# Ordering of repeated Activation and Vector work on shared scratch buffers in a raw-Bass group-norm plus displaced 3x3 smoothing kernel

A Trainium2 kernel in raw Bass, reviewed for correctness before it was run.

## The reference

~~~python
import numpy as np
import jax
import jax.numpy as jnp
def _softmax(x, axis=-1):
    return jax.nn.softmax(x, axis=axis)
def _gelu(x):
    return jax.nn.gelu(x, approximate=True)
def _silu(x):
    return jax.nn.silu(x)
def _sigmoid(x):
    return jax.nn.sigmoid(x)
def _layernorm(x, axis=-1, eps=1e-5):
    m = jnp.mean(x, axis=axis, keepdims=True)
    v = jnp.var(x, axis=axis, keepdims=True)
    return (x - m) / jnp.sqrt(v + eps)
def _scatter_add(tgt, idx, src, axis=0):
    return tgt.at[idx].add(src)
def _segment_sum(src, seg, n):
    return jax.ops.segment_sum(src, seg, n)
kernel_name = 'mk_conv_preact_d1_conv_nchw768_4b3d23'
def setup_inputs(seed: int = 0):
    np.random.seed(seed)
    _w = jnp.asarray
    def _rec_inputs():
        import jax
        import jax.numpy as jnp
        _gk = jax.random.key(seed)
        x = -4.65e-05 + 0.9999 * jax.random.normal(jax.random.fold_in(_gk, 1), (16, 768, 64, 64), jnp.float32)
        return x
    x = _rec_inputs()
    def _L0_conv_setup():
        import jax, jax.numpy as jnp
        from jax import lax
        import numpy as np
        H = W = 64
        SCALE = 64.0
        STRIDE = 16
        CHAN_PER_POS = 16
        KSIZE = 3
        SIGMA = 0.5
        BATCH = 16
        def _init_offset_grid():
            offs = []
            n = 3
            for ih in range(-n, n + 1):
                for iw in range(-n, n + 1):
                    if ih == 0 and iw == 0:
                        continue
                    offs.append([iw * STRIDE / SCALE, ih * STRIDE / SCALE])
            return np.array(offs, dtype=np.float32)
        def _displace(x, offset):
            B, C, h, w = x.shape
            F_off = offset.shape[0]
            bind = C // F_off
            off_px = offset * SCALE
            off_int = lax.stop_gradient(jnp.round(off_px))
            sub = off_px - off_int
            dx = jnp.repeat(off_int[:, 0].astype(jnp.int32), bind)
            dy = jnp.repeat(off_int[:, 1].astype(jnp.int32), bind)
            iy = jnp.arange(h)[None, :] - dy[:, None]
            ix = jnp.arange(w)[None, :] - dx[:, None]
            vy = (iy >= 0) & (iy < h)
            vx = (ix >= 0) & (ix < w)
            iyc = jnp.clip(iy, 0, h - 1)
            ixc = jnp.clip(ix, 0, w - 1)
            ch = jnp.arange(C)
            shifted = x[:, ch[:, None, None], iyc[:, :, None], ixc[:, None, :]]
            mask = (vy[:, :, None] & vx[:, None, :]).astype(x.dtype)
            shifted = shifted * mask[None]
            r = jnp.arange(KSIZE, dtype=x.dtype) - KSIZE // 2
            fx = r[None, :]
            fy = r[:, None]
            kx = fx[None] + sub[:, 0][:, None, None]
            ky = fy[None] + sub[:, 1][:, None, None]
            kern = jnp.exp(-(kx * kx + ky * ky) / (2.0 * SIGMA * SIGMA))
            kern = kern / kern.sum(axis=(1, 2), keepdims=True)
            kern_c = jnp.repeat(kern, bind, axis=0)
            out = lax.conv_general_dilated(shifted, kern_c[:, None, :, :], window_strides=(1, 1), padding='SAME', feature_group_count=C, dimension_numbers=('NCHW', 'OIHW', 'NCHW'))
            return out
        key = jax.random.key(seed)
        k1, k2 = jax.random.split(key)
        C = 48 * CHAN_PER_POS
        x = jax.random.normal(k1, (BATCH, C, H, W), dtype=jnp.float32)
        offset = jnp.asarray(_init_offset_grid()) + 0.01 * jax.random.normal(k2, (48, 2), dtype=jnp.float32)
        return {'x': x, 'offset': offset}
    _L0_conv_all = _L0_conv_setup()
    _L0_conv_in = {k: v for k, v in _L0_conv_all.items() if k in ('offset', )}
    del _L0_conv_all
    return {
        "x": x,
        "L0_conv_offset": _L0_conv_in["offset"],
    }
def reference(x, L0_conv_offset):
    import jax
    import jax.numpy as jnp
    def _L0_conv_ref(x, offset):
        import jax, jax.numpy as jnp
        from jax import lax
        import numpy as np
        H = W = 64
        SCALE = 64.0
        STRIDE = 16
        CHAN_PER_POS = 16
        KSIZE = 3
        SIGMA = 0.5
        BATCH = 16
        def _init_offset_grid():
            offs = []
            n = 3
            for ih in range(-n, n + 1):
                for iw in range(-n, n + 1):
                    if ih == 0 and iw == 0:
                        continue
                    offs.append([iw * STRIDE / SCALE, ih * STRIDE / SCALE])
            return np.array(offs, dtype=np.float32)
        def _displace(x, offset):
            B, C, h, w = x.shape
            F_off = offset.shape[0]
            bind = C // F_off
            off_px = offset * SCALE
            off_int = lax.stop_gradient(jnp.round(off_px))
            sub = off_px - off_int
            dx = jnp.repeat(off_int[:, 0].astype(jnp.int32), bind)
            dy = jnp.repeat(off_int[:, 1].astype(jnp.int32), bind)
            iy = jnp.arange(h)[None, :] - dy[:, None]
            ix = jnp.arange(w)[None, :] - dx[:, None]
            vy = (iy >= 0) & (iy < h)
            vx = (ix >= 0) & (ix < w)
            iyc = jnp.clip(iy, 0, h - 1)
            ixc = jnp.clip(ix, 0, w - 1)
            ch = jnp.arange(C)
            shifted = x[:, ch[:, None, None], iyc[:, :, None], ixc[:, None, :]]
            mask = (vy[:, :, None] & vx[:, None, :]).astype(x.dtype)
            shifted = shifted * mask[None]
            r = jnp.arange(KSIZE, dtype=x.dtype) - KSIZE // 2
            fx = r[None, :]
            fy = r[:, None]
            kx = fx[None] + sub[:, 0][:, None, None]
            ky = fy[None] + sub[:, 1][:, None, None]
            kern = jnp.exp(-(kx * kx + ky * ky) / (2.0 * SIGMA * SIGMA))
            kern = kern / kern.sum(axis=(1, 2), keepdims=True)
            kern_c = jnp.repeat(kern, bind, axis=0)
            out = lax.conv_general_dilated(shifted, kern_c[:, None, :, :], window_strides=(1, 1), padding='SAME', feature_group_count=C, dimension_numbers=('NCHW', 'OIHW', 'NCHW'))
            return out
        return _displace(x, offset)
    def _gn(v, G=32, eps=1e-5):
        B_, C_, H_, W_ = v.shape
        g = v.reshape(B_, G, C_ // G, H_, W_)
        m = jnp.mean(g, axis=(2, 3, 4), keepdims=True)
        s = jnp.var(g, axis=(2, 3, 4), keepdims=True)
        return ((g - m) / jnp.sqrt(s + eps)).reshape(v.shape)
    def _ln_c(v, eps=1e-6):
        m = jnp.mean(v, axis=1, keepdims=True)
        s = jnp.var(v, axis=1, keepdims=True)
        return (v - m) / jnp.sqrt(s + eps)
    def _ln_t(v, eps=1e-5):
        m = jnp.mean(v, axis=-1, keepdims=True)
        s = jnp.var(v, axis=-1, keepdims=True)
        return (v - m) / jnp.sqrt(s + eps)
    def _to_tokens(v):
        B_, C_, H_, W_ = v.shape
        return v.reshape(B_, C_, H_ * W_).transpose(0, 2, 1)
    def _from_tokens(t, like):
        B_, C_, H_, W_ = like.shape
        return t.transpose(0, 2, 1).reshape(B_, C_, H_, W_)
    x = x + _L0_conv_ref(_gn(x), L0_conv_offset)
    return x
_drawn_inputs = setup_inputs
def setup_inputs(seed=0):
    import zlib
    import numpy as np
    out = dict(_drawn_inputs(seed))
    spreads = {}
    factors = {}
    for name, (base, spread) in spreads.items():
        noise = np.random.default_rng([zlib.crc32(name.encode()), seed]).standard_normal(out[name].shape)
        drawn = base * np.exp(spread * noise) if base else spread * noise
        out[name] = jnp.asarray(drawn.astype(out[name].dtype))
    for name, factor in factors.items():
        out[name] = (out[name] * factor).astype(out[name].dtype)
    return out
~~~

## The kernel before

This version failed with a data race:

~~~text
RaceCondition: Single-core race (core 0)
WRITE(unused) without proper synchronization with prior op WRITE(unused) which is Activation instruction #3, but this WRITE is only synchronized with Activation instructions through #2.
Prior Instruction I-563 : ACT Activation wait:S[mean_ready]>=1 out=[dt.bfloat16@unused_set:[[4096, 128], [1, 4096]], dt.float32@squares_set:[[9, 128], [1, 1]]] in=[dt.float32@xs_set:[[36928, 128], [1, 4096]], dt.float32@neg_mean_set:[[3, 128], [1, 1]], 1, 0] func=ActivationFunctionType.Square  update:S[squares_ready]++1
Current Instruction I-564 : ACT Activation out=[dt.bfloat16@unused_set:[[4096, 128], [1, 4096]], dt.float32@squares_set+1:[[9, 128], [1, 1]]] in=[dt.float32@xs_set+4096:[[36928, 128], [1, 4096]], dt.float32@neg_mean_set:[[3, 128], [1, 1]], 1, 0] func=ActivationFunctionType.Square  update:S[squares_ready]++1
~~~

~~~python
import concourse.bass as bass
from concourse import mybir
from contextlib import ExitStack
def build(nc, x, offset, out):
    f32 = mybir.dt.float32
    i32 = mybir.dt.int32
    bf16 = mybir.dt.bfloat16
    ALU = mybir.AluOpType
    ACT = mybir.ActivationFunctionType
    P = 128
    BATCH, CHANNELS, H, W = x.shape
    PIX = H * W
    POSITIONS = offset.shape[0]
    TILE_CH = P // BATCH
    TILES = CHANNELS // TILE_CH
    TILES_PER_POSITION = CHANNELS // POSITIONS // TILE_CH
    GROUPS = 32
    GT = TILES // GROUPS
    GROUP_N = GT * TILE_CH * PIX
    SLOT_GROUPS = 3
    SLOTS = SLOT_GROUPS * GT
    ROUNDS = GROUPS // SLOT_GROUPS
    SCALE = 64.0
    EPS = 1e-5
    BANK = 512
    CHUNKS = PIX // BANK
    SIDES = [H, 52, 36, 20]
    LEAST = [0] + [H + 1 - s for s in SIDES[1:]]
    MOST = [a - 1 for a in LEAST[1:]] + [H]
    PAD = max(m + s - H for m, s in zip(MOST, SIDES))
    LEFT = PAD + 1
    PITCH = W + LEFT
    FRAME_ROWS = PAD + H + PAD + 2
    x_tiles = x.rearrange("b (j c) h w -> j b c (h w)", c=TILE_CH)
    out_tiles = out.rearrange("b (j c) h w -> j b c (h w)", c=TILE_CH)
    ctx = ExitStack()
    with ctx:
        def sb(name, shape, dt=f32):
            return ctx.enter_context(nc.sbuf_tensor(name, shape, dt))
        def pb(name, shape, dt=f32):
            return ctx.enter_context(nc.psum_tensor(name, shape, dt))
        def sem(name):
            return ctx.enter_context(nc.semaphore(name))
        xs = sb("xs", [P, SLOTS * PIX + W])
        frame = sb("frame", [P, FRAME_ROWS * PITCH])
        smooth = sb("smooth", [P, PIX])
        same_image = sb("same_image", [P, P])
        unused = sb("unused", [P, PIX], bf16)
        zeros = sb("zeros", [P, H])
        eps = sb("eps", [P, 1])
        neg_mean = sb("neg_mean", [P, SLOT_GROUPS])
        squares = sb("squares", [P, SLOTS])
        std = sb("std", [P, 1])
        var = sb("var", [P, 1])
        rstd0 = sb("rstd0", [P, 1])
        fix = sb("fix", [P, 2])
        rstd = sb("rstd", [P, 1])
        col_w = sb("col_w", [P, 3])
        side_w = sb("side_w", [P, POSITIONS, 2])
        base_w = sb("base_w", [P, POSITIONS, 3])
        table = sb("table", [P, POSITIONS, 4], i32)
        setup = smooth[:, 0:10 * 2 * POSITIONS].rearrange("p (n f a) -> p n f a", n=10, a=2)
        off = setup[:, 0]
        whole = setup[:, 1]
        rest = setup[:, 2]
        tmp = setup[:, 3]
        norm = setup[:, 4]
        kind = setup[:, 5]
        start = setup[:, 6]
        e = setup[:, 7:10]
        KIND, FROM, TO, EDGE = range(4)
        sum_ps = [pb(f"sum_ps{i}", [P, BANK]) for i in range(SLOT_GROUPS)]
        var_ps = pb("var_ps", [P, BANK])
        frame_v = frame[:, :].rearrange("p (r c) -> p r c", c=PITCH)
        frame_image = frame_v[:, PAD:PAD + H, LEFT:LEFT + W]
        loaded = [sem(f"loaded{s}") for s in range(SLOTS)]
        stored = [sem(f"stored{s}") for s in range(SLOTS)]
        offset_loaded = sem("offset_loaded")
        selector_step = sem("selector_step")
        selector_ready = sem("selector_ready")
        zeros_ready = sem("zeros_ready")
        exp_args_ready = sem("exp_args_ready")
        exps_ready = sem("exps_ready")
        setup_step = sem("setup_step")
        table_ready = sem("table_ready")
        sums_ready = sem("sums_ready")
        mean_ready = sem("mean_ready")
        squares_ready = sem("squares_ready")
        var_ready = sem("var_ready")
        std_ready = sem("std_ready")
        frame_copied = sem("frame_copied")
        frame_ready = sem("frame_ready")
        half_smooth = sem("half_smooth")
        smooth_ready = sem("smooth_ready")
        rstd_step = sem("rstd_step")
        col_w_ready = sem("col_w_ready")
        centre_added = sem("centre_added")
        above_added = sem("above_added")
        tile_done = sem("tile_done")
        block = ctx.enter_context(nc.Block())
        def slot_px(s, a=0, b=PIX):
            return xs[:, s * PIX + a:s * PIX + b]
        @block.sync
        def _(sp):
            sp.dma_start(off[:, :, :], offset.partition_broadcast(P)).then_inc(offset_loaded, 16)
            def load(tile, s):
                sp.dma_start(slot_px(s), x_tiles[tile]).then_inc(loaded[s], 16)
            def store(tile, s):
                sp.wait_ge(tile_done, tile + 1)
                sp.dma_start(out_tiles[tile], slot_px(s)).then_inc(stored[s], 16)
            def round_of(k, refills):
                for s in range(SLOTS):
                    store(k * SLOTS + s, s)
                    if 1 <= s <= refills:
                        sp.wait_ge(stored[s - 1], 16 * (k + 1))
                        load((k + 1) * SLOTS + s - 1, s - 1)
                if refills == SLOTS:
                    sp.wait_ge(stored[SLOTS - 1], 16 * (k + 1))
                    load((k + 1) * SLOTS + SLOTS - 1, SLOTS - 1)
            for s in range(SLOTS):
                load(s, s)
            with sp.Fori(0, ROUNDS - 1) as k:
                round_of(k, SLOTS)
            rest_tiles = TILES - ROUNDS * SLOTS
            round_of(ROUNDS - 1, rest_tiles)
            for s in range(rest_tiles):
                store(ROUNDS * SLOTS + s, s)
            for s in range(SLOTS):
                sp.wait_ge(stored[s], 16 * (ROUNDS + (s < rest_tiles)))
        @block.gpsimd
        def _(pool):
            nc.gpsimd.memset(zeros[:, :], 0.0)
            nc.gpsimd.memset(eps[:, :], EPS)
            nc.gpsimd.memset(frame[:, :], 0.0).then_inc(zeros_ready, 1)
            nc.gpsimd.memset(same_image[:, :], 1.0).then_inc(selector_step, 1)
            v = same_image[:, :].rearrange("p (b c) -> p b c", c=TILE_CH)
            pool.wait_ge(selector_step, 1)
            nc.gpsimd.affine_select(out=v, in_=v, compare_op=ALU.is_ge, fill=0.0, base=0,
                                    pattern=[[-TILE_CH, BATCH], [0, TILE_CH]],
                                    channel_multiplier=1).then_inc(selector_step, 1)
            pool.wait_ge(selector_step, 2)
            nc.gpsimd.affine_select(out=v, in_=v, compare_op=ALU.is_ge, fill=0.0, base=TILE_CH - 1,
                                    pattern=[[TILE_CH, BATCH], [0, TILE_CH]],
                                    channel_multiplier=-1).then_inc(selector_ready, 1)
        @block.tensor
        def _(pe):
            pe.wait_ge(selector_ready, 1)
            def sum_tile(b, i, k):
                s = b * GT + i
                pe.wait_ge(loaded[s], 16 * (k + 1))
                for c in range(CHUNKS):
                    last = nc.tensor.matmul(sum_ps[b][:, :], same_image[:, :],
                                            slot_px(s, c * BANK, (c + 1) * BANK),
                                            start=(i == 0 and c == 0), stop=(i == GT - 1 and c == CHUNKS - 1))
                if i == GT - 1:
                    last.then_inc(sums_ready, 1)
            def sum_squares(group, b):
                pe.wait_ge(squares_ready, GT * (group + 1))
                for i in range(GT):
                    s = b * GT + i
                    last = nc.tensor.matmul(var_ps[:, 0:1], same_image[:, :], squares[:, s:s + 1],
                                            start=(i == 0), stop=(i == GT - 1))
                last.then_inc(var_ready, 1)
            def group_of(k, b, first=False):
                sum_tile(b, 0, k)
                if not first:
                    sum_squares(k * SLOT_GROUPS + b - 1, (b - 1) % SLOT_GROUPS)
                for i in range(1, GT):
                    sum_tile(b, i, k)
            for b in range(SLOT_GROUPS):
                group_of(0, b, first=(b == 0))
            with pe.Fori(1, ROUNDS) as k:
                for b in range(SLOT_GROUPS):
                    group_of(k, b)
            left = GROUPS - ROUNDS * SLOT_GROUPS
            for b in range(left):
                group_of(ROUNDS, b)
            sum_squares(GROUPS - 1, left - 1)
        @block.scalar
        def _(act):
            act.wait_ge(exp_args_ready, 1)
            nc.scalar.activation(e[:, :, :, :], e[:, :, :, :], ACT.Exp, scale=-2.0).then_inc(exps_ready, 1)
            act.wait_ge(zeros_ready, 1)
            act.wait_ge(table_ready, 1)
            def mean(group, b):
                act.wait_ge(sums_ready, group + 1)
                nc.scalar.activation(sum_ps[b][:, :], sum_ps[b][:, :], ACT.Copy, scale=-1.0 / GROUP_N,
                                     accum_out=neg_mean[:, b:b + 1]).then_inc(mean_ready, 1)
            def square(b, i):
                s = b * GT + i
                nc.scalar.activation(unused[:, :], slot_px(s), ACT.Square, bias=neg_mean[:, b:b + 1],
                                     accum_out=squares[:, s:s + 1]).then_inc(squares_ready, 1)
            def fill_frame(group, b, i, first=False):
                tile = group * GT + i
                if not first:
                    act.wait_ge(smooth_ready, tile)
                nc.scalar.activation(frame_image, slot_px(b * GT + i).rearrange("p (r c) -> p r c", c=W),
                                     ACT.Identity, bias=neg_mean[:, b:b + 1]).then_inc(frame_copied, 1)
                position = tile // TILES_PER_POSITION
                edge = act.value_load(table[0:1, bass.ds(position, 1), EDGE:EDGE + 1],
                                      min_val=LEFT - 1, max_val=LEFT + W - 1)
                act.wait_ge(frame_copied, tile + 1)
                nc.scalar.activation(frame_v[:, PAD:PAD + H, bass.ds(edge, 1)],
                                     zeros[:, :].rearrange("p (r c) -> p r c", c=1),
                                     ACT.Copy).then_inc(frame_ready, 1)
            def deviation(group):
                act.wait_ge(var_ready, group + 1)
                nc.scalar.activation(std[:, :], var_ps[:, 0:1], ACT.Sqrt, bias=eps[:, :],
                                     scale=1.0 / GROUP_N).then_inc(std_ready, 1)
            def window(group, b, first=False, last=False):
                nb = (b + 1) % SLOT_GROUPS
                fill_frame(group, b, 0, first)
                deviation(group)
                fill_frame(group, b, 1)
                if not last:
                    mean(group + 1, nb)
                    act.wait_ge(mean_ready, group + 2)
                    square(nb, 0)
                    square(nb, 1)
                fill_frame(group, b, 2)
                if not last:
                    square(nb, 2)
            mean(0, 0)
            act.wait_ge(mean_ready, 1)
            for i in range(GT):
                square(0, i)
            for b in range(SLOT_GROUPS):
                window(b, b, first=(b == 0))
            with act.Fori(1, ROUNDS) as k:
                for b in range(SLOT_GROUPS):
                    window(k * SLOT_GROUPS + b, b)
            for g in range(ROUNDS * SLOT_GROUPS, GROUPS):
                window(g, g % SLOT_GROUPS, last=(g == GROUPS - 1))
        @block.vector
        def _(dve):
            steps = [0]
            def chained(ins):
                steps[0] += 1
                ins.then_inc(setup_step, 1)
                dve.wait_ge(setup_step, steps[0])
            V = nc.vector
            dve.wait_ge(offset_loaded, 16)
            FAR, ROUNDER = 1024.0, 1.5 * 2.0 ** 23
            chained(V.tensor_scalar(off[:, :, :], off[:, :, :], SCALE, FAR, ALU.mult, ALU.min))
            chained(V.tensor_scalar(off[:, :, :], off[:, :, :], -FAR, None, ALU.max))
            chained(V.tensor_scalar(whole[:, :, :], off[:, :, :], ROUNDER, None, ALU.add))
            chained(V.tensor_scalar(whole[:, :, :], whole[:, :, :], ROUNDER, None, ALU.subtract))
            chained(V.tensor_tensor(rest[:, :, :], off[:, :, :], whole[:, :, :], ALU.subtract))
            for k in range(3):
                chained(V.tensor_scalar(tmp[:, :, :], rest[:, :, :], float(k - 1), None, ALU.add))
                last = V.tensor_tensor(e[:, k], tmp[:, :, :], tmp[:, :, :], ALU.mult)
                if k < 2:
                    chained(last)
            last.then_inc(exp_args_ready, 1)
            chained(V.tensor_scalar(whole[:, :, :], whole[:, :, :], float(H), -float(H), ALU.min, ALU.max))
            size_d, below, shrink = tmp, norm, start
            chained(V.scalar_tensor_tensor(size_d[:, :, :], whole[:, :, :], -1.0, whole[:, :, :],
                                           ALU.mult, ALU.max))
            for n, least in enumerate(LEAST[1:]):
                step = float(SIDES[n] - SIDES[n + 1])
                to = kind if n == 0 else below
                chained(V.tensor_scalar(to[:, :, :], size_d[:, :, :], float(least), None, ALU.is_ge))
                if n == 0:
                    chained(V.tensor_scalar(shrink[:, :, :], to[:, :, :], step, None, ALU.mult))
                else:
                    chained(V.tensor_tensor(kind[:, :, :], kind[:, :, :], to[:, :, :], ALU.add))
                    chained(V.scalar_tensor_tensor(shrink[:, :, :], to[:, :, :], step, shrink[:, :, :],
                                                   ALU.mult, ALU.add))
            positive, window, edge = below, size_d, off
            chained(V.tensor_scalar(positive[:, :, :], whole[:, :, :], 0.0, None, ALU.is_gt))
            chained(V.tensor_tensor(start[:, :, :], shrink[:, :, :], positive[:, :, :], ALU.mult))
            chained(V.tensor_tensor(window[:, :, :], start[:, :, :], whole[:, :, :], ALU.subtract))
            chained(V.scalar_tensor_tensor(edge[:, :, :], positive[:, :, :], float(W + 1), whole[:, :, :],
                                           ALU.mult, ALU.subtract))
            chained(V.tensor_scalar(table[:, :, EDGE], edge[:, :, 0], float(LEFT - 1), None, ALU.add))
            chained(V.scalar_tensor_tensor(table[:, :, KIND], kind[:, :, 1], float(len(SIDES)),
                                           kind[:, :, 0], ALU.mult, ALU.add))
            chained(V.scalar_tensor_tensor(table[:, :, TO], start[:, :, 1], float(W), start[:, :, 0],
                                           ALU.mult, ALU.add))
            chained(V.scalar_tensor_tensor(edge[:, :, 1], window[:, :, 1], float(PITCH), window[:, :, 0],
                                           ALU.mult, ALU.add))
            V.tensor_scalar(table[:, :, FROM], edge[:, :, 1], float(PAD * PITCH + LEFT), None,
                            ALU.add).then_inc(table_ready, 1)
            dve.wait_ge(exps_ready, 1)
            chained(V.tensor_tensor(norm[:, :, :], e[:, 0], e[:, 1], ALU.add))
            chained(V.tensor_tensor(norm[:, :, :], norm[:, :, :], e[:, 2], ALU.add))
            chained(V.reciprocal(norm[:, :, :], norm[:, :, :]))
            chained(V.reciprocal(tmp[:, :, 0], e[:, 1, :, 0]))
            chained(V.tensor_tensor(side_w[:, :, 0], e[:, 0, :, 0], tmp[:, :, 0], ALU.mult))
            chained(V.tensor_tensor(side_w[:, :, 1], e[:, 2, :, 0], tmp[:, :, 0], ALU.mult))
            chained(V.tensor_tensor(tmp[:, :, 0], e[:, 1, :, 0], norm[:, :, 0], ALU.mult))
            chained(V.tensor_tensor(tmp[:, :, 0], tmp[:, :, 0], norm[:, :, 1], ALU.mult))
            for k in range(3):
                chained(V.tensor_tensor(base_w[:, :, k], e[:, k, :, 1], tmp[:, :, 0], ALU.mult))
            def reciprocal_std(group):
                dve.wait_ge(std_ready, group + 1)
                V.reciprocal(rstd0[:, :], std[:, :]).then_inc(rstd_step, 1)
                V.tensor_scalar(var[:, :], var_ps[:, 0:1], 1.0 / GROUP_N, EPS, ALU.mult,
                                ALU.add).then_inc(rstd_step, 1)
                dve.wait_ge(rstd_step, 5 * group + 2)
                V.tensor_scalar(fix[:, 0:1], var[:, :], rstd0[:, :], rstd0[:, :], ALU.mult,
                                ALU.mult).then_inc(rstd_step, 1)
                dve.wait_ge(rstd_step, 5 * group + 3)
                V.tensor_scalar(fix[:, 1:2], fix[:, 0:1], -0.5, 1.5, ALU.mult, ALU.add).then_inc(rstd_step, 1)
                dve.wait_ge(rstd_step, 5 * group + 4)
                V.tensor_tensor(rstd[:, :], fix[:, 1:2], rstd0[:, :], ALU.mult).then_inc(rstd_step, 1)
                dve.wait_ge(rstd_step, 5 * group + 5)
            def smooth_tile(rows, cols, group, i, tile, position, src, dst):
                def frame_window(shift):
                    v = frame[:, bass.ds(src + shift, rows * PITCH)]
                    return v.rearrange("p (r c) -> p r c", c=PITCH)[:, :, 0:cols]
                def x_window(a, b):
                    v = xs[:, bass.ds(dst + a * W, (b - a) * W)]
                    return v.rearrange("p (r c) -> p r c", c=W)[:, :, 0:cols]
                dve.wait_ge(frame_ready, tile + 1)
                sm = smooth[:, 0:rows * cols].rearrange("p (r c) -> p r c", c=cols)
                V.scalar_tensor_tensor(sm, frame_window(-1), side_w[:, bass.ds(position, 1), 0], frame_window(0),
                                       ALU.mult, ALU.add).then_inc(half_smooth, 1)
                dve.wait_ge(half_smooth, tile + 1)
                V.scalar_tensor_tensor(sm, frame_window(1), side_w[:, bass.ds(position, 1), 1], sm,
                                       ALU.mult, ALU.add).then_inc(smooth_ready, 1)
                if i == 0:
                    reciprocal_std(group)
                V.tensor_scalar(col_w[:, :], base_w[:, bass.ds(position, 1), :].rearrange("p a k -> p (a k)"),
                                rstd[:, :], None, ALU.mult).then_inc(col_w_ready, 1)
                dve.wait_ge(smooth_ready, tile + 1)
                dve.wait_ge(col_w_ready, tile + 1)
                V.scalar_tensor_tensor(x_window(0, rows), sm, col_w[:, 1:2], x_window(0, rows),
                                       ALU.mult, ALU.add).then_inc(centre_added, 1)
                dve.wait_ge(centre_added, tile + 1)
                V.scalar_tensor_tensor(x_window(1, rows), sm[:, 0:rows - 1], col_w[:, 0:1], x_window(1, rows),
                                       ALU.mult, ALU.add).then_inc(above_added, 1)
                dve.wait_ge(above_added, tile + 1)
                V.scalar_tensor_tensor(x_window(0, rows - 1), sm[:, 1:rows], col_w[:, 2:3], x_window(0, rows - 1),
                                       ALU.mult, ALU.add).then_inc(tile_done, 1)
            def choose(kind_of, low, high, emit):
                if high - low == 1:
                    emit(low)
                    return
                middle = (low + high) // 2
                with dve.If(kind_of < middle):
                    choose(kind_of, low, middle, emit)
                with dve.Else():
                    choose(kind_of, middle, high, emit)
            with dve.Fori(0, GROUPS) as g:
                base = (g % SLOT_GROUPS) * (GT * PIX)
                for i in range(GT):
                    tile = g * GT + i
                    position = tile // TILES_PER_POSITION
                    def entry(n, top):
                        return dve.value_load(table[0:1, bass.ds(position, 1), n:n + 1], min_val=0, max_val=top)
                    kind_of = entry(KIND, len(SIDES) ** 2 - 1)
                    src = entry(FROM, FRAME_ROWS * PITCH)
                    dst = entry(TO, (H - SIDES[-1]) * (W + 1))
                    def emit(code):
                        ky, kx = divmod(code, len(SIDES))
                        rows, cols = SIDES[ky], SIDES[kx]
                        most = (PAD + MOST[ky]) * PITCH + LEFT + MOST[kx]
                        smooth_tile(rows, cols, g, i, tile, position,
                                    src.with_bounds(min_val=1, max_val=most),
                                    (base + i * PIX + dst).with_bounds(min_val=0, max_val=(SLOTS - 1) * PIX + (H - rows) * W + W - cols))
                    choose(kind_of, 0, len(SIDES) ** 2, emit)
def kernel(x, L0_conv_offset):
    import numpy as np
    import concourse.bacc as bacc
    from concourse.bass_utils import run_bass_kernel_spmd
    nc = bacc.Bacc("TRN2", target_bir_lowering=False, num_devices=1)
    arrays = {"x_dram": np.ascontiguousarray(x), "offset_dram": np.ascontiguousarray(L0_conv_offset)}
    aps = [nc.dram_tensor(name, a.shape, mybir.dt.from_np(a.dtype), kind="ExternalInput").ap()
           for name, a in arrays.items()]
    out = nc.dram_tensor("out_dram", x.shape, mybir.dt.float32, kind="ExternalOutput").ap()
    build(nc, *aps, out)
    r = run_bass_kernel_spmd(nc, [arrays], core_ids=[0])
    return r.results[0]["out_dram"]
~~~

## The change

The kernel normalises each group of 24 channels, shifts channels by a per-position offset, smooths them with a 3x3 Gaussian and adds the result to x in place, streaming 96 tiles through nine SBUF slots. This change makes every Square on the Activation engine wait for the previous one, so that the shared `unused` output is written by one instruction at a time. On the Vector engine each tile now waits for the previous tile's last instruction before it reuses `smooth`, `col_w` and the other small buffers. The end of setup gives `tile_done` its first count, and the stores' thresholds move up by one to match.

~~~diff
--- before.py
+++ after.py
@@ -105,9 +105,9 @@
             sp.dma_start(off[:, :, :], offset.partition_broadcast(P)).then_inc(offset_loaded, 16)
             def load(tile, s):
                 sp.dma_start(slot_px(s), x_tiles[tile]).then_inc(loaded[s], 16)
             def store(tile, s):
-                sp.wait_ge(tile_done, tile + 1)
+                sp.wait_ge(tile_done, tile + 2)
                 sp.dma_start(out_tiles[tile], slot_px(s)).then_inc(stored[s], 16)
             def round_of(k, refills):
                 for s in range(SLOTS):
                     store(k * SLOTS + s, s)
@@ -185,10 +185,12 @@
             def mean(group, b):
                 act.wait_ge(sums_ready, group + 1)
                 nc.scalar.activation(sum_ps[b][:, :], sum_ps[b][:, :], ACT.Copy, scale=-1.0 / GROUP_N,
                                      accum_out=neg_mean[:, b:b + 1]).then_inc(mean_ready, 1)
-            def square(b, i):
+            def square(group, b, i, first=False):
                 s = b * GT + i
+                if not first:
+                    act.wait_ge(squares_ready, group * GT + i)
                 nc.scalar.activation(unused[:, :], slot_px(s), ACT.Square, bias=neg_mean[:, b:b + 1],
                                      accum_out=squares[:, s:s + 1]).then_inc(squares_ready, 1)
             def fill_frame(group, b, i, first=False):
                 tile = group * GT + i
@@ -214,17 +216,17 @@
                 fill_frame(group, b, 1)
                 if not last:
                     mean(group + 1, nb)
                     act.wait_ge(mean_ready, group + 2)
-                    square(nb, 0)
-                    square(nb, 1)
+                    square(group + 1, nb, 0)
+                    square(group + 1, nb, 1)
                 fill_frame(group, b, 2)
                 if not last:
-                    square(nb, 2)
+                    square(group + 1, nb, 2)
             mean(0, 0)
             act.wait_ge(mean_ready, 1)
             for i in range(GT):
-                square(0, i)
+                square(0, 0, i, first=(i == 0))
             for b in range(SLOT_GROUPS):
                 window(b, b, first=(b == 0))
             with act.Fori(1, ROUNDS) as k:
                 for b in range(SLOT_GROUPS):
@@ -290,9 +292,10 @@
             chained(V.tensor_tensor(side_w[:, :, 1], e[:, 2, :, 0], tmp[:, :, 0], ALU.mult))
             chained(V.tensor_tensor(tmp[:, :, 0], e[:, 1, :, 0], norm[:, :, 0], ALU.mult))
             chained(V.tensor_tensor(tmp[:, :, 0], tmp[:, :, 0], norm[:, :, 1], ALU.mult))
             for k in range(3):
-                chained(V.tensor_tensor(base_w[:, :, k], e[:, k, :, 1], tmp[:, :, 0], ALU.mult))
+                last = V.tensor_tensor(base_w[:, :, k], e[:, k, :, 1], tmp[:, :, 0], ALU.mult)
+            last.then_inc(tile_done, 1)
             def reciprocal_std(group):
                 dve.wait_ge(std_ready, group + 1)
                 V.reciprocal(rstd0[:, :], std[:, :]).then_inc(rstd_step, 1)
                 V.tensor_scalar(var[:, :], var_ps[:, 0:1], 1.0 / GROUP_N, EPS, ALU.mult,
@@ -311,8 +314,9 @@
                     return v.rearrange("p (r c) -> p r c", c=PITCH)[:, :, 0:cols]
                 def x_window(a, b):
                     v = xs[:, bass.ds(dst + a * W, (b - a) * W)]
                     return v.rearrange("p (r c) -> p r c", c=W)[:, :, 0:cols]
+                dve.wait_ge(tile_done, tile + 1)
                 dve.wait_ge(frame_ready, tile + 1)
                 sm = smooth[:, 0:rows * cols].rearrange("p (r c) -> p r c", c=cols)
                 V.scalar_tensor_tensor(sm, frame_window(-1), side_w[:, bass.ds(position, 1), 0], frame_window(0),
                                        ALU.mult, ALU.add).then_inc(half_smooth, 1)
~~~

## The check

The check is the build for the chip, then a run in the instruction-level simulator with its race detector on. The run must end, and the outputs must be finite and agree with the reference within bounds. The ways it can end:

A. it passes
B. a data race: two accesses to the same memory (SBUF, PSUM or DRAM) that nothing orders, a PSUM bank conflict among them
C. a semaphore race: a wait that different increments can meet, or an increment or clear that is not ordered with a wait and can change what the wait sees
D. deadlock or hang: instructions wait on each other for ever, whether the build finds the cycle, the simulator stops, or the run times out
E. NaN or inf turns up in an output or on the way
F. wrong values: finite, but they differ from the reference by more than the check allows
G. a read of memory that was never written or still holds another tile's data, or an access out of bounds
H. the build refuses the kernel: no space, an operand or instruction that the hardware rules do not allow, or a check of the builder such as low-precision accumulation
I. the chip stops the program with an error

## The review, before the run

Sizes: 96 tiles, 32 groups of GT=3, 9 slots, 10 full rounds and 6 remaining tiles. PAD=20, LEFT=21, PITCH=85, FRAME_ROWS=106.

**`unused` (the reported race).** Square n = group*3+i is increment n+1 of `squares_ready`. It waits `act.wait_ge(squares_ready, group * GT + i)`, so squares 0..n-1 are complete. The prologue leaves 3, and the first Square of window(0), `square(1, 1, 0)`, waits for 3. Window(g) waits for 3g+3, 3g+4 and 3g+5 in program order. All call sites pass the new arguments. Only Activation increments this semaphore.

**`tile_done`.** Setup adds 1 at the last `base_w` write and tile t brings the count to t+2. The store waits `tile + 2`, which is exact. The Vector wait `tile + 1` means tile t-1 has ended; tile 0 needs only the setup count. The two earlier `base_w` writes carry no increment, but they precede the third on an in-order engine. The error text, "through #2", shows that the detector counts that way. `steps` counts only chained instructions, so no `setup_step` wait is left short.

**`smooth`, `col_w`, `rstd`, `fix`, `var`.** Readers in the previous tile end before its `tile_done`. Within a tile, `half_smooth`, `smooth_ready`, `col_w_ready`, `centre_added` and `above_added` order each step. `rstd_step` gains 5 per group and the waits 5g+2 to 5g+5 agree.

**`frame`.** The Activation copy waits `smooth_ready >= tile`, so both Vector reads of tile-1 are over. The edge column waits for `frame_copied`. Vector waits for `frame_ready`, so its read follows both writes. The Pool memset is covered by `zeros_ready`.

**`var_ps`, `std`.** Activation reads `var_ps` first, and Vector reads it only after `std_ready`, so the two engines never share the bank at once. The next PE write waits for square(g+1,2). That square follows `fill_frame(g,b,2)`, which waits for `smooth_ready >= 3g+2`. Vector's read of group g precedes that count.

**`sum_ps[b]`, `neg_mean`, `squares`.** PE reuses bank b only after `loaded` for the next round. That load follows a store, `tile_done`, `frame_ready` and therefore mean(g). The `neg_mean` column is rewritten three groups later, after `frame_copied` and `squares_ready` waits. PE's reads of old `squares` columns precede the `sums_ready` that mean(g+3) waits for.

**xs slots.** A reload waits for the slot's `stored` count, and the store waits for the final Vector add. PE and Activation reads are ordered through `sums_ready` and `frame_ready`. `x_window` slices run past a slot by up to 44 elements before the column cut, but the elements accessed end at the slot boundary.

**Progress.** sum_squares(g) sits behind the first load of group g+1, which needs the tile at 3(g-2)+1. mean(g+1) needs tile 3(g-1). Both belong to earlier windows, so no cycle appears. In the last round slots 0..5 are refilled and the final waits are 176 and 160.

**Indices and numerics.** `FROM` has minimum 1, so shift -1 reaches 0. The largest slice end is 8926, below 9010. Right overflow reaches frame column 105, which wraps to column 20 of the next row, still padding. The edge column is W-dx for dx>0 and |dx|-1 for dx<0, matching SAME padding after the shift. Windows of 52, 36 and 20 cover shifts from 13, 29 and 45. The tap weights factor as e0/e1, 1, e2/e1 times the vertical terms. One Newton step refines rstd. The `unused` output is bf16, but the accumulator sums fp32 results, as the Trainium skill's page on ScalarE activation tables states.

**Space.** No buffer was added and the earlier version built and ran.

The place that deserves the least trust is the steady state after the first squares, because the earlier run stopped before it. Its longest transitive chain runs from the DMA `loaded` back through SP and Vector to Activation's use of `sum_ps`. Each link has an explicit wait.

A 0.82, B 0.08, C 0.02, D 0.02, E 0.01, F 0.03, G 0.01, H 0.005, I 0.005.

Forecast: A

## The result

The version passed the check.

## Why

**`unused`, the accesses the earlier run stopped at.** The earlier run named two consecutive Square instructions writing `unused`. The detector held the second to be "only synchronized with Activation instructions through #2". Program order on one engine was therefore not accepted as order between the two.

The new line `act.wait_ge(squares_ready, group * GT + i)` closes this. Square n, with n = group*3+i, waits for n, and n Squares come before it. The prologue makes 3. Each window but the last then issues three more, waiting for 3g+3, 3g+4 and 3g+5. One more in the threshold would have made a Square wait for its own increment, which is a hang.

The `first` flag is not what saves the start. The threshold there would be 0, which is already met.

**`smooth`, between tiles.** The last add of tile t reads `sm` and `col_w[:, 2:3]`. The first smoothing step of tile t+1 overwrites `smooth`. In the old code nothing between them waited for that last add: `frame_ready` depends on `smooth_ready`, which rises before the three adds.

The new `dve.wait_ge(tile_done, tile + 1)` orders the two. Whether the detector would have reported this place next is not run, because the earlier run ended sooner.

**The shifted count.** `last.then_inc(tile_done, 1)` gives one count at the end of setup, and tile t then brings the total to t+2. The Vector wait `tile + 1` means that tile t-1 is done, or that setup is done for tile 0. This matters there too, since the setup scratch lies in `smooth`.

Three slips would have broken it:
- Without the setup increment, tile 0 would wait for a count that only it can raise.
- With `tile + 2` in the Vector wait, the same hang follows.
- With the old `tile + 1` in `store`, a slot could go out while its tile was still being added to.

**Dropped chaining in setup.** The three `base_w` writes go to different columns and read inputs that none of them writes, so they need no order among themselves. Only the third increments. The first two rest on the detector counting an engine's instructions up to a number, as its "through #2" shows.

**PSUM and slots in steady state.** Vector reads `var_ps` only after `std_ready`, so it follows the Activation read. The next matmuls into `var_ps` wait for Squares of the next group, and the last of those follows `fill_frame(group, b, 2)`. That call waits for `smooth_ready` at 3g+2, which comes after Vector's `var_ps` read in the first tile of the group.

A slot is reloaded only after its own `stored` count. The last waits are 176 for six slots and 160 for three.

**Not settled.** No run removes one of the new waits alone. The pass shows that the set suffices for this check, not that each member is needed.

## On a chip

The pass leaves open the accuracy of ScalarE's table-driven Exp and Sqrt on a chip. The Trainium skill's page "ScalarE: Activation LUTs" gives Sqrt a loose error budget, and the kernel refines the reciprocal with one Newton step. Ordering of same-engine reuse rests on explicit semaphores in the code, with the first two `base_w` instructions covered only by the third's count and in-order completion; no run on a chip is shown.

## The review in hindsight

The forecast was right. The deciding step was counting both changed semaphores from their first increment: the prologue leaves `squares_ready` at 3 and the first window waits for 3, while setup gives `tile_done` its first 1 and tile t ends at t+2. Following that shift to all its users, the Vector wait and `store`, closed both the hang and the early-store possibilities.

Reading the detector's "through #2" as an in-order instruction count also let it accept the two `base_w` writes that no longer increment anything.

One small gap: it said that readers in the previous tile end before its `tile_done`, but it did not spell out that the old code lacked any such order for `smooth`. That would have explained why the Vector half of the change was made, beyond the reported `unused` race. Saying that the earlier version "built and ran" is generous, since that run stopped at the race, though the review does say later that it stopped before the steady state.

## What to carry to other kernels

When a race report names one scratch buffer rewritten by consecutive instructions of one engine, look for every other buffer reused from trip to trip in the same way and order those too. When a semaphore gains an extra starting count, recompute every wait on it, on all engines, for the first, a middle and the last trip. The Trainium skill's page "VectorE: DVE Perf Modes" likewise warns that same-engine program order does not make a read after a write safe, and names a semaphore as one thing that removes the fault. The reuses ordered here are a write after a write and a write after a read, which that measurement does not cover.
